# A change to a kernel

A Trainium2 kernel in raw Bass. Each change is traced through the code before it is run; then its result is given, and at the end why.

## The inputs

From the reference program:

~~~python
kernel_name = 'mk_xattn_ffn_d1_seqx_r4_72ed70'
~~~

The reference program's inputs, by name, type and shape:

~~~text
x: float32 [2, 1024, 256]
ctx_1024: float32 [2, 154, 256]
L0_xattn_Wq: float32 [256, 256]
L0_xattn_bq: float32 [256]
L0_xattn_Wkv: float32 [256, 512]
L0_xattn_bkv: float32 [512]
L0_xattn_Wo: float32 [256, 256]
L0_xattn_bo: float32 [256]
L0_ffn_Wg: float32 [256, 8]
L0_ffn_bg: float32 [8]
L0_ffn_W1: float32 [8, 256, 1024]
L0_ffn_b1: float32 [8, 1024]
L0_ffn_W2: float32 [8, 1024, 256]
L0_ffn_b2: float32 [8, 256]
~~~

## The kernel

This version passes the check below. Parts that the changes do not touch are left out, as marked.

~~~python
import math
from contextlib import ExitStack
import numpy as np
import concourse.bass as bass
from concourse import mybir
P = 128
B, NQ, NK, D = 2, 1024, 154, 256
H, DH = 16, 16
E, F = 8, 1024
NT = B * NQ // P
DC = D // P
FC = F // P
NP = H // 2
KW = 160
EXT = 2 * P
LIST = B * NQ + P
NBLK = (2 * B * NQ - E) // P + E
SPARE = NBLK - 2 * B * NQ // P
T1 = NT - 4
K1 = 2 * T1 - (E - 1)
WORDS = 3
XROWS = E * LIST + SPARE * P
ROW = 2 * D + 8
UNITS = E * 4
LAST = NT + 2
GROUPS = [(0, 3), (3, 3), (6, 2), (8, 3), (11, 3), (14, 2)]
NG = len(GROUPS)
NS = 5
NSTAGE = 4
EPS = 1e-5
KINK = NQ - NK
SX, SW = 2.0**8, 2.0**8
SCALE = 1 / math.sqrt(DH)
SQ, SK = 2.0**6 * SCALE, 2.0**8
S_SCORE = 2.0**14
S_ROW = 2.0**6
S_H = 2.0**6
SLOPES = [2.0 ** (-8.0 * (h + 1) / H) for h in range(H)]
R_BIAS, R_MAX, R_END = 48, 50, 64
C_ID = 0
C_IOTA = C_ID + P
C_BLK = C_IOTA + E
C_HALF = C_BLK + NBLK
C_MINUS = C_HALF + 1
C_MASK = C_MINUS + 1
C_SLOPE = C_MASK + 4
C_LE = C_SLOPE + NK
C_ROW = C_LE + E * E
C_POW = C_ROW + 1
C_END = C_POW + E
H_TRI, H_ONE = 0, P
H_BASE, H_SMALL = 2 * P, 2 * P + E
H_END = H_SMALL + P
N_KEYS = 352
K_END = 2 * N_KEYS + NP * 3 * P
A_WK, A_BK, A_BQ = 0, 512, 514
A_CTX, A_END = 770, 770 + DC * B * EXT
A_ONE = A_CTX + DC * EXT
V_W, V_B, V_CTX, V_END = 0, 512, 768, 768 + DC * B * P
O_W, O_WG, O_BG, O_B1, O_BO = 0, 512, 528, 536, 600
O_END = O_BO + D
# ... lines 62 to 106 left out
    def rows(w):
        return w.reshape(DC, P, -1).transpose(1, 0, 2).reshape(P, -1)
    def by_head(w):
        return w.reshape(-1, NP, 2, DH).transpose(0, 2, 3, 1).reshape(w.shape[0], D)
    def spread(v):
        return np.broadcast_to(v.reshape(1, -1), (P, v.size))
# ... lines 113 to 116 left out
    def by_key(keys):
        return keys.reshape(B, -1, DC, P).transpose(3, 0, 2, 1).reshape(P, -1)
# ... lines 119 to 132 left out
def program(nc, x, w1, w2, bias2, pack_a, wq, pack_v, pack_o, b_qk, c32_in, c16_in, kink_in, ids_in, q_rows, k_row, out):
    f32, f16, i32, u32 = mybir.dt.float32, mybir.dt.float16, mybir.dt.int32, mybir.dt.uint32
    ALU = mybir.AluOpType
    ACT = mybir.ActivationFunctionType
    AX = mybir.AxisListType
    ds = bass.ds
    xlist = nc.dram_tensor("xlist", [XROWS, ROW // 2], i32, kind="Internal").ap()
    kd = nc.dram_tensor("kd", [2, R_MAX, NP, B, NK], f16, kind="Internal").ap()
    qd = nc.dram_tensor("qd", [4, 2, R_END, NP, P], f16, kind="Internal").ap()
    md = nc.dram_tensor("md", [2, P, 32], f16, kind="Internal").ap()
    out_rows = out.rearrange("b n d -> (b n) d")
    x_rows = x.rearrange("b n d -> (b n) d")
    with ExitStack() as ctx:
        def sb(name, shape, dt):
            return ctx.enter_context(nc.sbuf_tensor(name, shape, dt))
        def sem(name):
            return ctx.enter_context(nc.semaphore(name))
        c32 = sb("c32", [P, C_END], f32)
        c16 = sb("c16", [P, H_END], f16)
        ids = sb("ids", [P, NT + 1], i32)
        wts = sb("wts", [P, E, 4, 2048], f16)
        stage = sb("stage", [P, NSTAGE, 1024], f32)
        late = sb("late", [P, O_END], f32)
        pad_rows = sb("pad_rows", [P, ROW], f16)
        sched_f = sb("sched_f", [P, 2, 2 * WORDS * E], f32)
        sched_i = sb("sched_i", [1, 2, NBLK + 1], i32)
        cnt_f = sb("cnt_f", [P, 4, E], f32)
        cnt_i = sb("cnt_i", [P, 3, E], i32)
        ident = c32[:, C_ID:C_ID + P]
        tri16 = c16[:, H_TRI:H_TRI + P]
        one16 = c16[:, H_ONE:H_ONE + P]
# ... lines 164 to 166 left out
        b1T = late[:, O_B1:O_B1 + E * FC]
# ... lines 168 to 170 left out
        def words(n):
            at[0] += n
            assert at[0] <= 11616
            return area[:, at[0] - n:at[0]]
# ... lines 175 to 185 left out
        pay = [spent[:, 4 * D + 4 * n:4 * D + 4 * (n + 1)] for n in range(4)]
        h32 = [ptu_w[:, n * F:(n + 1) * F] for n in range(2)]
        hh_ = [qs_w[:, n * F:(n + 1) * F].bitcast(f16).rearrange("p (s k) -> p s k", s=2) for n in range(2)]
        o_sb = sb("o_sb", [P, 512], f32)
        o32 = sb("o32", [P, D], f32)
        xn2 = sb("xn2", [P, D], f32)
        rows = sb("rows", [P, 2, ROW], f16)
        oT = sb("oT", [P, D], f32)
        x2T = sb("x2T", [P, D], f32)
        small = sb("small", [P, 8], f32)
        mx = sb("mx", [P, H], f32)
        nb16 = sb("nb16", [P, 32], f16)
        nbT = sb("nbT", [P, 2, 32], f16)
        rec = sb("rec", [P, H], f32)
        lg = sb("lg", [P, E], f32)
        m8 = sb("m8", [P, E], f32)
        e8 = sb("e8", [P, E], f32)
# ... lines 203 to 208 left out
        st1, mv1, rs1 = sb("st1", [P, 6], f32), sb("mv1", [P, 2], f32), sb("rs1", [P, 3], f32)
        st2, mv2, rs2 = sb("st2", [P, 6], f32), sb("mv2", [P, 2], f32), sb("rs2", [P, 2], f32)
        ysb = [spent[:, 2 * ROW + n * D:2 * ROW + (n + 1) * D] for n in range(2)]
        scratch = sb("scratch", [P, (NBLK - K1) * E], f32)
        done_f, d_f = sb("done_f", [P, E + 1], f32), sb("d_f", [P, E + 1], f32)
        d0_rows = sb("d0_rows", [P, 1], f32)
        wsel = sb("wsel", [P, 4, 2], f32)
        row_id = sb("row_id", [P, 4], i32)
        warm = sb("warm", [P, 1], f32)
        bk16, fold = sb("bk16", [H, 2 * DH], f32), sb("fold", [H, DH + 2], f32)
        bo_hl = sb("bo_hl", [2, D], f16)
        def region(e, half):
            return wts[:, e, 2 * half:2 * half + 2, :].rearrange("p a k -> p (a k)").bitcast(f32)
# ... lines 222 to 243 left out
        ps = ctx.enter_context(nc.psum_tensor("ps", [P, 8, 512], f32))
# ... lines 245 to 247 left out
        S = {n: sem(n) for n in """c_in c16_in a_in0 a_in1 wq_in v_in o_in bqk_in kink_in q_init z_kk z_vv z_vt z_pad z_nb z_cum padid list_init
            fold_d wkb_d bks_d k_ps kb_ps k32_d k_hi k_lo kb_d kb_hi kb_lo kd_w0 kd_w1 kk_init kk_in0 kk_in1 v_ps vt_d v_done
            x_in0 x_in1 x_in2 x_in3 x_in4 x_in5 x_in6 x_in7 x2_out
            w_stage0 w_stage1 w_stage2 w_stage3 w_hi w_lo0 w_lo1 w_lo2 w_lo3 bo_up bo_hi bo_lo
            st1_d mv1_d ve1_d rstd1 shift1 xn_d xnT_ps xnT_d q_ps q_hi q_lo qd_w0 qd_w1 qd_w2 qd_w3 q_in0 q_in1 q_in2 q_in3
            s_ps mx_d nb_d nbT_d md_w0 md_w1 m_in0 m_in1 m_in2 m_in3 st_ps p_done pv_d oe_d otr_ps rec_d o_norm oT_ps oT_d pr_ps x2_d
            st2_d mv2_d ve2_d rstd2 xn2_d xs_hi xs_lo x2T_ps x2T_d lg_ps lg_d m8_d mi_d nm_d e8_d oh_d sel_d
            cum_d rk_ps ohr_d pos_d gates tail_d scat0 scat1
            c1_ps cnt_ps z_done sched sched_done n_done pads b2_in
            xt_in0 xt_in1 xt_in2 xt_in3 h_ps_d h_done hh_hi hh_lo y_ps_d yb_d wa_d wb_d ex_d y_done added""".split()}
        s = type("Sems", (), S)
        def wait(eng, semaphore, value):
            if value > 0:
                eng.wait_ge(semaphore, value)
        def stages(i):
            return [i + n if 0 <= i + n < NT else None for n in (5, 4, 2, 0, -1, -2)]
        def first_row(t):
            return (t % B) * NQ + (t // B) * P
        def kink_of(t):
            n = t // B - (NQ // P - 2)
            return n if n >= 0 else None
        def weight_units(i):
            count = lambda j: 2 if 0 <= j < 15 or j == 16 else 0
            first = sum(count(j) for j in range(i))
            return list(range(first, first + count(i)))
# ... lines 273 to 277 left out
            return wts[:, e, lo, n * 1024:(n + 1) * 1024].rearrange("p (c k) -> p c k", c=4)
        def staged(u):
            return stage[:, u % NSTAGE, :].rearrange("p (c k) -> p c k", c=4)
        def experts(eng, phase):
            eng.wait_ge(s.sched_done, 2 * (phase + 1))
            _, words_ = nc.values_load_multi_w_load_instructions(sched_i[0:1, 1, WORDS * phase:WORDS * (phase + 1)], engines=[eng.engine],
                                                                 min_val=0, max_val=E ** E - 1,
                                                                 skip_runtime_bounds_check_because="eight numbers of no more than E - 1")
            return [(words_[k // E] >> (3 * (k % E))) & (E - 1) for k in range((K1, NBLK - K1)[phase])]
        def expert_at(t):
            return t if t < K1 else WORDS * E + t - K1
        def pad_lists(eng, which):
            eng.wait_ge(s.n_done, 1)
            eng.wait_ge(s.padid, 1)
            _, lengths = nc.values_load_multi_w_load_instructions(cnt_i[0:1, 0, which[0]:which[-1] + 1], engines=[eng.engine],
                                                                  min_val=0, max_val=B * NQ,
                                                                  skip_runtime_bounds_check_because="a list's length")
            for e, length in zip(which, lengths):
                eng.dma_start(xlist[ds(length + e * LIST, P), :], pad_rows[:].bitcast(i32)).then_inc(s.pads, 16)
        block = ctx.enter_context(nc.Block())
        @block.sync
        def _(sp):
            def load_x(t):
                if t >= 8:
                    sp.wait_ge(s.x2_out, 16 * (t - 7))
                    sp.wait_ge(s.xn2_d, t - 7)
                sp.dma_start(xr[:, t % 8, :], x_rows[ds(first_row(t), P), :]).then_inc(S[f"x_in{t % 8}"], 16)
            def store(t):
                sp.wait_ge(s.x2_d, t + 1)
                wait(sp, s.x2_out, 16 * t)
                sp.dma_start(out_rows[ds(first_row(t), P), :], xr[:, t % 8, :]).then_inc(s.x2_out, 16)
            def load_w(u):
                e, second, n, place = u // 4, u % 4 // 2, u % 2, u % NSTAGE
                wait(sp, S[f"w_lo{place}"], u // NSTAGE)
                if second:
                    sp.dma_start(staged(u), w2[e, n * 512:(n + 1) * 512, :].rearrange("(c p) d -> p c d", p=P)).then_inc(S[f"w_stage{place}"], 16)
                else:
                    sp.dma_start(stage[:, place, :], w1[e, n * P:(n + 1) * P, :]).then_inc(S[f"w_stage{place}"], 16)
# ... lines 316 to 324 left out
            def q_init_or_read(t):
                if t >= 4:
                    sp.wait_ge(S[f"q_in{t % 4}"], 16 * (t // 4))
# ... lines 328 to 339 left out
            def read_m(t):
                sp.wait_ge(S[f"md_w{t % 2}"], 16 * (t // 2 + 1))
                src = md[t % 2].rearrange("(j h n) t -> h n j t", j=4, h=4)[0:2]
                sp.dma_start(qs[R_MAX:R_MAX + 65:64, t % 4, :, :].rearrange("p n (j t) -> p n j t", j=4), src).then_inc(S[f"m_in{t % 4}"], 16)
# ... lines 344 to 454 left out
        def _(pool):
# ... lines 456 to 462 left out
            def pad_ids():
                pool.wait_ge(s.c16_in, 32)
                pool.wait_ge(s.z_pad, 1)
                pool.tensor_copy(pad_rows[:, 2 * D:2 * D + 2].bitcast(i32), ids[:, NT:NT + 1]).then_inc(s.padid, 1)
            def rstd1(t):
                pool.wait_ge(s.mv1_d, t + 1)
                wait(pool, s.xn_d, t)
                pool.tensor_scalar(rs1[:, 0:1], mv1[:, 1:2], EPS, 1.0, ALU.add, ALU.mult).then_inc(s.ve1_d, 1)
                pool.wait_ge(s.ve1_d, t + 1)
                pool.tensor_tensor(rs1[:, 1:2], rs1[:, 0:1], c32[:, C_HALF:C_HALF + 1], ALU.pow).then_inc(s.rstd1, 1)
                pool.wait_ge(s.rstd1, t + 1)
                pool.tensor_scalar(rs1[:, 2:3], mv1[:, 0:1], rs1[:, 1:2], -1.0, ALU.mult, ALU.mult).then_inc(s.shift1, 1)
            def rstd2(t):
                pool.wait_ge(s.mv2_d, t + 1)
                wait(pool, s.xn2_d, t)
                pool.tensor_scalar(rs2[:, 0:1], mv2[:, 1:2], EPS, 1.0 / (SX * SX), ALU.add, ALU.mult).then_inc(s.ve2_d, 1)
                pool.wait_ge(s.ve2_d, t + 1)
                pool.tensor_tensor(rs2[:, 1:2], rs2[:, 0:1], c32[:, C_HALF:C_HALF + 1], ALU.pow).then_inc(s.rstd2, 1)
            def least(t):
                pool.wait_ge(s.m8_d, t + 1)
                wait(pool, s.e8_d, t)
                pool.tensor_scalar(small[:, 0:1], m8[:, 0:1], -1.0, None, ALU.mult).then_inc(s.nm_d, 1)
            def chosen(t):
                pool.wait_ge(s.oh_d, t + 1)
                wait(pool, s.rk_ps, t)
                pool.tensor_tensor(sel[:], oh[:, 0, :], oh[:, 1, :], ALU.add).then_inc(s.sel_d, 1)
                pool.wait_ge(s.sel_d, t + 1)
                wait(pool, s.cum_d, t)
                pool.tensor_tensor(cum[:, (t + 1) % 2, :], cum[:, t % 2, :], sel[:], ALU.add).then_inc(s.cum_d, 1)
            def weights_of(t, q):
                words_ = rows[:, q, 2 * D:ROW]
                z, zsum = e8[:, 1:2], small[:, 1:2]
                pool.tensor_copy(words_[:, 0:2].bitcast(i32), ids[:, t:t + 1]).then_inc(s.tail_d, 1)
                pool.wait_ge(s.e8_d, t + 1)
                pool.tensor_scalar(small[:, 2:3], zsum, 1e-8, 1.0, ALU.mult, ALU.add).then_inc(s.gates, 1)
                pool.wait_ge(s.mi_d, t + 1)
                pool.tensor_copy(words_[:, 2:4].bitcast(f32), mi[:, 0:1]).then_inc(s.tail_d, 1)
                pool.wait_ge(s.gates, 4 * t + 1)
                pool.tensor_tensor(small[:, 3:4], small[:, 2:3], z, ALU.add).then_inc(s.gates, 1)
                pool.wait_ge(s.gates, 4 * t + 2)
                pool.tensor_tensor(small[:, 4:5], small[:, 3:4], c32[:, C_MINUS:C_MINUS + 1], ALU.pow).then_inc(s.gates, 1)
                pool.wait_ge(s.gates, 4 * t + 3)
                pool.tensor_tensor(words_[:, 6:8].bitcast(f32), small[:, 4:5], z, ALU.mult).then_inc(s.gates, 1)
                pool.wait_ge(s.gates, 4 * t + 4)
                pool.tensor_tensor(words_[:, 4:6].bitcast(f32), small[:, 4:5], words_[:, 6:8].bitcast(f32), ALU.subtract).then_inc(s.tail_d, 1)
            def rows_lo(t, q):
                pool.wait_ge(s.xs_hi, t + 1)
                pool.tensor_tensor(rows[:, q, D:2 * D], xn2[:], rows[:, q, 0:D], ALU.subtract).then_inc(s.xs_lo, 1)
            def dispatch(t, q):
                pool.wait_ge(s.xs_lo, t + 1)
                pool.wait_ge(s.tail_d, 3 * (t + 1))
                pool.wait_ge(s.pos_d, t + 1)
                for c in range(2):
                    pool.indirect_dma_start(
                        out=xlist, out_offset=bass.IndirectOffsetOnAxis(ap=pos[:, q, c:c + 1], axis=0),
                        in_=rows[:, q, :].bitcast(i32), in_offset=None).then_inc(S[f"scat{q}"], 16)
            def turn(i):
                f1, f2, sc, mt, b1, b2 = stages(i)
                if b2 is not None and b2 > 0:
                    dispatch(b2 - 1, (b2 - 1) % 2)
                if b2 is not None:
                    rows_lo(b2, b2 % 2)
                    least(b2)
                    chosen(b2)
                if f1 is not None:
                    rstd1(f1)
                if b2 is not None:
                    weights_of(b2, b2 % 2)
                if b1 is not None:
                    rstd2(b1)
                if i == 1:
                    pad_ids()
            def add_block(t):
                pool.wait_ge(s.y_done, t + 1)
                wait(pool, s.added, 16 * t)
                pool.indirect_dma_start(
                    out=out_rows, out_offset=bass.IndirectOffsetOnAxis(ap=row_id[:, t % 4:t % 4 + 1], axis=0),
                    in_=ysb[t % 2], in_offset=None, bounds_check=B * NQ - 1, oob_is_err=False,
                    compute_op=ALU.add).then_inc(s.added, 16)
            for t in range(5):
                rstd1(t)
            for i in range(NT):
                turn(i)
            turn(NT)
            dispatch(NT - 2, (NT - 2) % 2)
            pool.wait_ge(s.x2_out, 16 * NT)
            add_block(0)
            rows_lo(NT - 1, (NT - 1) % 2)
            least(NT - 1)
            chosen(NT - 1)
            add_block(1)
            weights_of(NT - 1, (NT - 1) % 2)
            dispatch(NT - 1, (NT - 1) % 2)
            for t in range(2, NBLK):
                add_block(t)
            pool.wait_ge(s.added, 16 * NBLK)
        @block.scalar
        def _(act):
            def split_w_hi(u):
# ... lines 562 to 568 left out
                if u == 4 * (E - 2):
                    act.wait_ge(s.v_done, 10)
                nc.scalar.activation(unit_place(u, 0), staged(u), ACT.Copy, scale=SW).then_inc(s.w_hi, 1)
            def exps(t, k):
                act.wait_ge(s.st_ps, NS * t + k + 1)
                wait(act, s.pv_d, 4 * (t - 1) + k)
                dst = ptt[:, t % 2, :] if k == 0 else ptu[:, k - 1, :]
                nc.scalar.activation(dst, ps[:, 3 + (NS * t + k) % 2, :], ACT.Exp, scale=1.0 / S_SCORE).then_inc(s.p_done, 1)
            def value(n):
                r, b = n // B, n % B
# ... lines 579 to 622 left out
            def output_out(t):
                act.wait_ge(s.pv_d, 4 * t + 4)
                wait(act, s.otr_ps, t)
                nc.scalar.copy(o_sb[:], o_ps).then_inc(s.oe_d, 1)
            def second_turned(t):
                act.wait_ge(s.x2T_ps, t + 1)
                wait(act, s.lg_ps, t)
                nc.scalar.copy(x2T[:], misc[:, 0:D]).then_inc(s.x2T_d, 1)
                wait(act, S[f"scat{t % 2}"], 32 * (t // 2))
                act.wait_ge(s.xn2_d, t + 1)
                nc.scalar.copy(rows[:, t % 2, 0:D], xn2[:]).then_inc(s.xs_hi, 1)
            def output_turned(t):
                act.wait_ge(s.oT_ps, t + 1)
                wait(act, s.pr_ps, t)
                nc.scalar.copy(oT[:], misc[:, 0:D]).then_inc(s.oT_d, 1)
            def residual_out(t):
                act.wait_ge(s.pr_ps, t + 1)
                nc.scalar.copy(xr[:, t % 8, :], misc[:, D:2 * D]).then_inc(s.x2_d, 1)
            def routing_exp(t):
                act.wait_ge(s.nm_d, t + 1)
                wait(act, s.tail_d, 3 * t)
                nc.scalar.activation(e8[:], m8[:], ACT.Exp, bias=small[:, 0:1], accum_out=small[:, 1:2]).then_inc(s.e8_d, 1)
            def normed1(t):
                act.wait_ge(s.shift1, t + 1)
                wait(act, s.xnT_ps, t)
                nc.scalar.activation(xn, xr[:, t % 8, :], ACT.Identity, bias=rs1[:, 2:3], scale=rs1[:, 1:2]).then_inc(s.xn_d, 1)
            def turned(t):
                act.wait_ge(s.xnT_ps, t + 1)
                wait(act, s.q_ps, t)
                nc.scalar.copy(xnT, q_ps[:, 0:D]).then_inc(s.xnT_d, 1)
            def query(t):
                act.wait_ge(s.q_ps, t + 1)
                if t >= 2:
                    act.wait_ge(S[f"qd_w{(t - 2) % 4}"], 48 * ((t - 2) // 4 + 1))
                nc.scalar.activation(q16[:, t % 2, 0, :], q_ps[:, D:2 * D], ACT.Copy, scale=SQ).then_inc(s.q_hi, 1)
            def key_hi(b):
                act.wait_ge(s.k32_d, 2 * (b + 1))
                nc.scalar.copy(k16[:, b, 0], k32[:, b]).then_inc(s.k_hi, 1)
            def bias_hi(b):
                act.wait_ge(s.kb_d, b + 1)
                nc.scalar.copy(kb16[:, b, 0], kb32[:, b]).then_inc(s.kb_hi, 1)
# ... lines 664 to 691 left out
            def gelu_half(k, e):
                t, m, par = k // 2, k % 2, k // 2 % 2
                act.wait_ge(s.h_ps_d, k + 1)
                wait(act, s.hh_lo, k - 3)
                for f in range(4):
                    c = 4 * m + f
                    last = nc.scalar.activation(h32[par][:, c * P:(c + 1) * P], h_ps[par][m][:, f * P:(f + 1) * P],
                                                ACT.Gelu_apprx_tanh, bias=b1T[:, ds(e[t] * FC + c, 1)], scale=1.0 / (SX * SW))
                last.then_inc(s.h_done, 1)
            output_out(NT - 1)
            act.wait_ge(s.o_in, 16)
            e = experts(act, 0)
            second_turned(NT - 2)
            routing_exp(NT - 2)
# ... lines 706 to 722 left out
        def _(dve):
            def norm1(t):
                dve.wait_ge(S[f"x_in{t % 8}"], 16 * (t // 8 + 1))
                wait(dve, s.mv1_d, t)
                dve.bn_stats(st1[:], xr[:, t % 8, :]).then_inc(s.st1_d, 1)
                dve.wait_ge(s.st1_d, t + 1)
                wait(dve, s.xn_d, t)
                dve.bn_aggr(mv1[:], st1[:]).then_inc(s.mv1_d, 1)
            def normed2(t):
                dve.wait_ge(s.rstd2, t + 1)
                wait(dve, s.x2T_ps, t)
                wait(dve, s.xs_hi, t)
                wait(dve, s.xs_lo, t)
                dve.tensor_scalar(xn2[:], xr[:, t % 8, :], mv2[:, 0:1], rs2[:, 1:2], ALU.subtract, ALU.mult).then_inc(s.xn2_d, 1)
            def query_lo(t):
                dve.wait_ge(s.q_hi, t + 1)
                dve.scalar_tensor_tensor(out=q16[:, t % 2, 1, :], in0=q_ps[:, D:2 * D], scalar=SQ, in1=q16[:, t % 2, 0, :],
                                         op0=ALU.mult, op1=ALU.subtract).then_inc(s.q_lo, 1)
# ... lines 741 to 759 left out
            def keys_out(b):
                for hh in range(2):
                    dve.wait_ge(s.k_ps, 2 * b + hh + 1)
                    dve.tensor_scalar(k32[:, b, hh], ps[:, hh, b * NK:(b + 1) * NK], SK, bk_s[:, hh:hh + 1], ALU.mult, ALU.add).then_inc(s.k32_d, 1)
# ... lines 764 to 781 left out
            def split_w_lo(u):
                dve.wait_ge(s.w_hi, u + 1)
                dve.scalar_tensor_tensor(out=unit_place(u, 1), in0=staged(u), scalar=SW, in1=unit_place(u, 0),
                                         op0=ALU.mult, op1=ALU.subtract).then_inc(S[f"w_lo{u % NSTAGE}"], 1)
# ... lines 786 to 793 left out
            def maxima(t, g):
                first, n = GROUPS[g]
                dve.wait_ge(s.s_ps, NG * t + g + 1)
                dve.tensor_reduce(mx[:, first:first + n], ps[:, (NG * t + g) % 3, 0:n * KW].rearrange("p (h k) -> p h k", h=n)[:, :, 0:NK],
                                  AX.X, ALU.max).then_inc(s.mx_d, 1)
            def output_normed(t):
                dve.wait_ge(s.otr_ps, t + 1)
                ov = o_ps.rearrange("p (h d) -> p h d", h=H)
                dve.reciprocal(rec[:], ov[:, :, DH]).then_inc(s.rec_d, 1)
                dve.wait_ge(s.rec_d, t + 1)
                wait(dve, s.oT_ps, t)
                dve.tensor_tensor(o32[:].rearrange("p (h d) -> p h d", h=H), ov[:, :, 0:DH],
                                  rec[:].unsqueeze(2).to_broadcast([P, H, DH]), ALU.mult).then_inc(s.o_norm, 1)
            def routed(t):
                dve.wait_ge(s.lg_ps, t + 1)
                dve.scalar_tensor_tensor(out=lg[:], in0=misc[:, 256:256 + E], scalar=1.0 / SX, in1=bg_bc, op0=ALU.mult,
                                         op1=ALU.add).then_inc(s.lg_d, 1)
                dve.wait_ge(s.lg_d, t + 1)
                wait(dve, s.e8_d, t)
                dve.max(m8[:], lg[:]).then_inc(s.m8_d, 1)
                dve.wait_ge(s.m8_d, t + 1)
                wait(dve, s.tail_d, 3 * t)
                dve.max_index(mi[:], m8[:], lg[:]).then_inc(s.mi_d, 1)
                dve.wait_ge(s.mi_d, t + 1)
                wait(dve, s.sel_d, t)
                wait(dve, s.ohr_d, t)
                dve.tensor_tensor(oh[:], c32[:, C_IOTA:C_IOTA + E].unsqueeze(1).to_broadcast([P, 2, E]),
                                  mi[:, 0:2].unsqueeze(2).to_broadcast([P, 2, E]), ALU.is_equal).then_inc(s.oh_d, 1)
            def residual(t):
                dve.wait_ge(s.x2_d, t + 1)
                wait(dve, s.mv2_d, t)
                dve.bn_stats(st2[:], xr[:, t % 8, :]).then_inc(s.st2_d, 1)
            def aggregated(t):
                dve.wait_ge(s.st2_d, t + 1)
                wait(dve, s.xn2_d, t)
                dve.bn_aggr(mv2[:], st2[:]).then_inc(s.mv2_d, 1)
            n_sched = [0]
            def then(ins):
                n_sched[0] += 1
                ins.then_inc(s.sched, 1)
                dve.wait_ge(s.sched, n_sched[0])
            blk = c32[:, C_BLK:C_BLK + NBLK]
            sums = scratch[:, 0:E * E].rearrange("p (e f) -> p e f", e=E)
            def summed(out_, of):
                then(dve.tensor_tensor(sums, c32[:, C_LE:C_LE + E * E].rearrange("p (e f) -> p e f", e=E),
                                       of.unsqueeze(1).to_broadcast([P, E, E]), ALU.mult))
                then(dve.tensor_reduce(out_, sums, AX.X, ALU.add))
            def ended_by(first, n, ends):
                phase = int(first > 0)
                ended = scratch[:, 0:n * E].rearrange("p (b e) -> p b e", e=E)
                expert = sched_f[:, 1, expert_at(first):expert_at(first) + n]
                groups = sched_f[0:1, 1, expert_at(first):expert_at(first) + WORDS * E].rearrange("p (w k) -> p w k", k=E)
                shifted = sched_f[0:1, 0, expert_at(first):expert_at(first) + WORDS * E].rearrange("p (w k) -> p w k", k=E)
                then(dve.tensor_tensor(ended, blk[:, 0:n].unsqueeze(2).to_broadcast([P, n, E]),
                                       ends.unsqueeze(1).to_broadcast([P, n, E]), ALU.is_ge))
                then(dve.tensor_reduce(expert, ended, AX.X, ALU.add))
                then(dve.tensor_scalar(expert, expert, float(E - 1), None, ALU.min))
                then(dve.tensor_tensor(shifted, groups, c32[0:1, C_POW:C_POW + E].unsqueeze(1).to_broadcast([1, WORDS, E]), ALU.mult))
                with nc.allow_low_precision(reason="whole numbers below 2^24"):
                    dve.tensor_reduce(sched_i[0:1, 1, WORDS * phase:WORDS * (phase + 1)], shifted, AX.X, ALU.add).then_inc(s.sched_done, 1)
            def rows_of(first, n, gain, more=None):
                ended = scratch[:, 0:n * E].rearrange("p (b e) -> p b e", e=E)
                gained = sched_f[:, 0, expert_at(first):expert_at(first) + n]
                then(dve.tensor_tensor(ended, ended, gain.unsqueeze(1).to_broadcast([P, n, E]), ALU.mult))
                then(dve.tensor_reduce(gained, ended, AX.X, ALU.add))
                if more is not None:
                    then(dve.tensor_scalar(gained, gained, more, None, ALU.add))
                dve.scalar_tensor_tensor(out=sched_i[0:1, 0, first:first + n], in0=blk[0:1, 0:n], scalar=float(P), in1=gained[0:1, :],
                                         op0=ALU.mult, op1=ALU.add).then_inc(s.sched_done, 1)
            def full_blocks():
                dve.memset(done_f[:], 0.0).then_inc(s.z_done, 1)
                dve.memset(d_f[:], 0.0).then_inc(s.z_done, 1)
                dve.memset(sched_f[:], 0.0).then_inc(s.z_done, 1)
                dve.wait_ge(s.c1_ps, 1)
                then(dve.tensor_copy(cnt_i[:, 1, :], ps[:, 0, 0:E]))
# ... lines 869 to 871 left out
            def first_schedule():
                dve.wait_ge(s.z_done, 3)
                then(dve.tensor_scalar(cnt_f[:, 3, :], cnt_f[:, 1, :], -float(P), float(LIST), ALU.mult, ALU.add))
                ended_by(0, K1, cnt_f[:, 2, :])
                dve.wait_ge(s.sched_done, 1)
                rows_of(0, K1, cnt_f[:, 3, :])
                then(dve.tensor_scalar(done_f[:, 1:E + 1], cnt_f[:, 2, :], float(K1), None, ALU.min))
                then(dve.tensor_tensor(d_f[:, 0:E], done_f[:, 1:E + 1], done_f[:, 0:E], ALU.subtract))
            def lengths():
                dve.wait_ge(s.cnt_ps, 1)
                then(dve.tensor_copy(cnt_i[:, 0, :], misc[:, 0:E]))
                dve.tensor_scalar(cnt_f[:, 0, :], misc[:, 0:E], float(P - 1), None, ALU.add).then_inc(s.n_done, 1)
# ... lines 884 to 901 left out
            def turn(i):
# ... lines 903 to 921 left out
                if b2 is not None:
                    routed(b2)
                if i == NT - 2:
                    first_schedule()
                if sc is not None:
                    maxima(sc, 3)
                if f1 is not None:
                    norm1(f1)
                for u in earlier[1:2] if i < NT - 1 else []:
                    split_w_lo(u)
                if sc is not None:
                    maxima(sc, 4)
                for u in units[0:1]:
# ... lines 935 to 945 left out
            def positions(t):
                dve.wait_ge(s.rk_ps, t + 1)
                dve.wait_ge(s.oh_d, t + 1)
                dve.tensor_tensor(ohr[:], oh[:], misc[:, 264:264 + E].unsqueeze(1).to_broadcast([P, 2, E]), ALU.mult).then_inc(s.ohr_d, 1)
                dve.wait_ge(s.ohr_d, t + 1)
                wait(dve, S[f"scat{t % 2}"], 32 * (t // 2))
                with nc.allow_low_precision(reason="whole numbers below 2^24"):
                    dve.tensor_reduce(pos[:, t % 2, :], ohr[:], AX.X, ALU.add).then_inc(s.pos_d, 1)
# ... lines 954 to 983 left out
            def split_h(k):
                t, m, par = k // 2, k % 2, k // 2 % 2
                cols = slice(m * 512, (m + 1) * 512)
                dve.wait_ge(s.h_done, k + 1)
                wait(dve, s.y_ps_d, t - 1)
                dve.tensor_scalar(hh_[par][:, 0, cols], h32[par][:, cols], S_H, None, ALU.mult).then_inc(s.hh_hi, 1)
                dve.wait_ge(s.hh_hi, k + 1)
                dve.scalar_tensor_tensor(out=hh_[par][:, 1, cols], in0=h32[par][:, cols], scalar=S_H, in1=hh_[par][:, 0, cols],
                                         op0=ALU.mult, op1=ALU.subtract).then_inc(s.hh_lo, 1)
            def extract(t):
                slot = t % 4
                dve.wait_ge(S[f"xt_in{slot}"], 32 * (t // 4 + 1))
                wait(dve, s.y_done, t - 3)
                dve.scalar_tensor_tensor(out=wsel[:, slot, 0:1], in0=pay[slot][:, 1:2], scalar=sched_f[:, 1, expert_at(t):expert_at(t) + 1],
                                         in1=pay[slot][:, 2:3], op0=ALU.is_equal, op1=ALU.mult).then_inc(s.wa_d, 1)
                wait(dve, s.added, 16 * (t - 3))
                dve.tensor_copy(row_id[:, slot:slot + 1], pay[slot][:, 0:1].bitcast(i32)).then_inc(s.wb_d, 1)
                dve.wait_ge(s.wa_d, t + 1)
                dve.tensor_tensor(wsel[:, slot, 1:2], wsel[:, slot, 0:1], pay[slot][:, 3:4], ALU.add).then_inc(s.ex_d, 1)
            def weigh(t, e):
                par = t % 2
                dve.wait_ge(s.y_ps_d, t + 1)
                wait(dve, s.added, 16 * (t - 1))
                dve.scalar_tensor_tensor(out=ysb[par], in0=y_ps[par][:, 0:D], scalar=1.0 / (S_H * SW), in1=b2bc[:, ds(e * D, D)],
                                         op0=ALU.mult, op1=ALU.add).then_inc(s.yb_d, 1)
                dve.wait_ge(s.yb_d, 2 * t + 1)
                dve.scalar_tensor_tensor(out=ysb[par], in0=y_ps[par][:, D:2 * D], scalar=1.0 / (S_H * SW), in1=ysb[par],
                                         op0=ALU.mult, op1=ALU.add).then_inc(s.yb_d, 1)
                dve.wait_ge(s.yb_d, 2 * t + 2)
                dve.wait_ge(s.ex_d, t + 1)
                dve.tensor_scalar(ysb[par], ysb[par], wsel[:, t % 4, 1:2], None, ALU.mult).then_inc(s.y_done, 1)
            positions(NT - 3)
            normed2(NT - 2)
            output_normed(NT - 1)
            routed(NT - 2)
            e = experts(dve, 0)
            for k in range(2 * NBLK + 4):
                if k < 2 * NBLK:
                    split_h(k)
                if k % 2 and k < 2 * NBLK:
                    extract(k // 2)
                if k == 2:
# ... lines 1026 to 1028 left out
                    positions(NT - 2)
                    normed2(NT - 1)
                    dve.wait_ge(s.b2_in, 16)
                if k % 2 == 0 and k >= 4:
                    if k == 2 * K1 + 4:
                        e = e + experts(dve, 1)
                    weigh(k // 2 - 2, e[k // 2 - 2])
                if k == 5:
                    routed(NT - 1)
                if k == 7:
                    positions(NT - 1)
                if k == 9:
                    split_w_lo(UNITS - 2)
                if k == 11:
                    split_w_lo(UNITS - 1)
                if k == 13:
# ... lines 1045 to 1057 left out
        def _(pe):
            def mm(out_, lhsT, rhs, start, stop, skip=False):
                return nc.tensor.matmul(out_, lhsT, rhs, start=start, stop=stop, skip_group_check=skip)
            THREE = ((0, 0), (0, 1), (1, 0))
# ... lines 1062 to 1098 left out
            def diagonal(p, n):
                at_ = 2 * N_KEYS + (3 * p + n) * P
                return kinks[:, at_:at_ + P]
# ... lines 1102 to 1174 left out
            def second_turned(t):
                pe.wait_ge(s.xn2_d, t + 1)
                wait(pe, s.ohr_d, t)
                for c in range(DC):
                    last = nc.tensor.transpose(misc[:, c * P:(c + 1) * P], xn2[:, c * P:(c + 1) * P], ident)
                last.then_inc(s.x2T_ps, 1)
            def output_turned(t):
                pe.wait_ge(s.oe_d, t + 1)
                for g in range(4):
                    last = nc.tensor.transpose(o_ps[:, g * P:(g + 1) * P], o_sb[:, g * P:(g + 1) * P], ident)
                last.then_inc(s.otr_ps, 1)
# ... lines 1186 to 1289 left out
            def up(k, f, w1e):
                t, m, par = k // 2, k % 2, k // 2 % 2
                if f == 0 and m == 0:
                    pe.wait_ge(S[f"xt_in{t % 4}"], 32 * (t // 4 + 1))
                if f == 0 and m == 1 and k >= 3:
                    wait(pe, s.yb_d, 2 * ((k - 3) // 2 - 1))
                c8 = 4 * m + f
                for c in range(DC):
                    for a, z in THREE:
                        last = mm(h_ps[par][m][:, f * P:(f + 1) * P], w1e[:, a, c * F + c8 * P:c * F + (c8 + 1) * P],
                                  xT[t % 4][:, (2 * z + c) * P:(2 * z + c + 1) * P],
                                  c == 0 and (a, z) == (0, 0), c == 1 and (a, z) == (1, 0))
                if f == 3:
                    last.then_inc(s.h_ps_d, 1)
            def down(k, f, w2e):
                t, c, par = k // 2, 4 * (k % 2) + f, k // 2 % 2
                if c == 0 and k + 3 >= 2 * NBLK:
                    wait(pe, s.yb_d, 2 * (t - 1))
                if f == 0:
                    pe.wait_ge(s.hh_lo, k + 1)
                mm(y_ps[par], hh_[par][:, 0, c * P:(c + 1) * P], w2e[:, 2 * c * D:2 * (c + 1) * D], c == 0, False)
                last = mm(y_ps[par][:, 0:D], hh_[par][:, 1, c * P:(c + 1) * P], w2e[:, 2 * c * D:(2 * c + 1) * D], False, c == FC - 1)
                if c == FC - 1:
                    last.then_inc(s.y_ps_d, 1)
            def drained(k):
                if k == 0:
                    logits(NT - 2)
                if k == 1:
                    output_back(NT - 1)
                if k == 2:
                    output_product(NT - 1)
                if k == 3:
                    ranked(NT - 2)
                if k == 4:
                    second_turned(NT - 1)
                if k == 5:
                    logits(NT - 1)
                if k == 7:
                    ranked(NT - 1)
                if k == 10:
                    pe.wait_ge(s.cum_d, NT)
                    pe.wait_ge(s.ohr_d, NT)
                    mm(misc[:, 0:E], one16, cum[:, NT % 2, :], True, True).then_inc(s.cnt_ps, 1)
            for n in range(NSTAGE):
                pe.wait_ge(S[f"w_lo{n}"], (UNITS - 2 - n + NSTAGE - 1) // NSTAGE)
            e = experts(pe, 0)
            output_turned(NT - 1)
            second_turned(NT - 2)
            for k in range(2 * NBLK + 3):
                if k == 2 * K1:
                    e = e + experts(pe, 1)
                if k == 2 * (K1 - T1 + 1) + 3:
                    for n in range(NSTAGE):
                        pe.wait_ge(S[f"w_lo{n}"], UNITS // NSTAGE)
                ahead, here = k < 2 * NBLK, k >= 3
                if ahead:
                    w1e = wts[:, ds(e[k // 2], 1), 0:2, :].rearrange("p o a k -> p (o a) k")
                if here:
                    w2e = wts[:, ds(e[(k - 3) // 2], 1), 2:4, :].rearrange("p o a k -> p (o a k)")
                for f in range(4):
                    if ahead:
                        up(k, f, w1e)
                    if here:
                        down(k - 3, f, w2e)
                    if f == 1 and k % 2 and k // 2 + 1 in range(1, len(e)):
                        pe.lower_val(e[k // 2 + 1])
                drained(k)
_NAMES = ["x", "w1", "w2", "b2", "pack_a", "wq", "pack_v", "pack_o", "b_qk"]
def kernel(**inputs):
    import concourse.bacc as bacc
    from concourse.bass_utils import run_bass_kernel_spmd
    nc = bacc.Bacc("TRN2", target_bir_lowering=False, num_devices=1)
    arrays, args = {}, []
    given = laid_out({n: np.asarray(a) for n, a in inputs.items()})
    for name, a in [(n, given[n]) for n in _NAMES] + list(constants().items()):
        arrays[f"in_{name}"] = a
        args.append(nc.dram_tensor(f"in_{name}", a.shape, mybir.dt.from_np(a.dtype), kind="ExternalInput").ap())
    args.append(nc.dram_tensor("out_0", (B, NQ, D), mybir.dt.float32, kind="ExternalOutput").ap())
    program(nc, *args)
    result = run_bass_kernel_spmd(nc, [arrays], core_ids=[0])
    return result.results[0]["out_0"]
~~~

## The check

Each version is built for the chip and then run in the instruction-level simulator with its race detector on. The run must end, and the outputs must be finite and agree with the reference within bounds. A version can fail by a data race, a semaphore race, a deadlock, NaN or inf, wrong values, a read of memory that it has not written, or a refusal by the build. The simulator fills memory that was never written with NaN and refuses most reads of bytes that still belong to an earlier tile.

## Change 1, to the kernel above

~~~diff
--- before.py
+++ after.py
@@ -18,7 +18,7 @@
 SPARE = NBLK - 2 * B * NQ // P
 T1 = NT - 4
 K1 = 2 * T1 - (E - 1)
-WORDS = 3
+FIVE, WORDS = 5, 5
 XROWS = E * LIST + SPARE * P
 ROW = 2 * D + 8
 UNITS = E * 4
@@ -154,7 +154,7 @@
         stage = sb("stage", [P, NSTAGE, 1024], f32)
         late = sb("late", [P, O_END], f32)
         pad_rows = sb("pad_rows", [P, ROW], f16)
-        sched_f = sb("sched_f", [P, 2, 2 * WORDS * E], f32)
+        sched_f = sb("sched_f", [P, 2, 2 * WORDS * FIVE], f32)
         sched_i = sb("sched_i", [1, 2, NBLK + 1], i32)
         cnt_f = sb("cnt_f", [P, 4, E], f32)
         cnt_i = sb("cnt_i", [P, 3, E], i32)
@@ -192,7 +192,7 @@
         rows = sb("rows", [P, 2, ROW], f16)
         oT = sb("oT", [P, D], f32)
         x2T = sb("x2T", [P, D], f32)
-        small = sb("small", [P, 8], f32)
+        small = sb("small", [P, 1], f32)
         mx = sb("mx", [P, H], f32)
         nb16 = sb("nb16", [P, 32], f16)
         nbT = sb("nbT", [P, 2, 32], f16)
@@ -212,7 +212,7 @@
         scratch = sb("scratch", [P, (NBLK - K1) * E], f32)
         done_f, d_f = sb("done_f", [P, E + 1], f32), sb("d_f", [P, E + 1], f32)
         d0_rows = sb("d0_rows", [P, 1], f32)
-        wsel = sb("wsel", [P, 4, 2], f32)
+        wsel = sb("wsel", [P, 4, 4], f32)
         row_id = sb("row_id", [P, 4], i32)
         warm = sb("warm", [P, 1], f32)
         bk16, fold = sb("bk16", [H, 2 * DH], f32), sb("fold", [H, DH + 2], f32)
@@ -252,9 +252,9 @@
             st1_d mv1_d ve1_d rstd1 shift1 xn_d xnT_ps xnT_d q_ps q_hi q_lo qd_w0 qd_w1 qd_w2 qd_w3 q_in0 q_in1 q_in2 q_in3
             s_ps mx_d nb_d nbT_d md_w0 md_w1 m_in0 m_in1 m_in2 m_in3 st_ps p_done pv_d oe_d otr_ps rec_d o_norm oT_ps oT_d pr_ps x2_d
             st2_d mv2_d ve2_d rstd2 xn2_d xs_hi xs_lo x2T_ps x2T_d lg_ps lg_d m8_d mi_d nm_d e8_d oh_d sel_d
-            cum_d rk_ps ohr_d pos_d gates tail_d scat0 scat1
+            cum_d rk_ps ohr_d pos_d tail_d scat0 scat1
             c1_ps cnt_ps z_done sched sched_done n_done pads b2_in
-            xt_in0 xt_in1 xt_in2 xt_in3 h_ps_d h_done hh_hi hh_lo y_ps_d yb_d wa_d wb_d ex_d y_done added""".split()}
+            xt_in0 xt_in1 xt_in2 xt_in3 h_ps_d h_done hh_hi hh_lo y_ps_d yb_d wa_d wb_d wc_d wd_d we_d ex_d y_done added""".split()}
         s = type("Sems", (), S)
         def wait(eng, semaphore, value):
             if value > 0:
@@ -281,11 +281,13 @@
         def experts(eng, phase):
             eng.wait_ge(s.sched_done, 2 * (phase + 1))
             _, words_ = nc.values_load_multi_w_load_instructions(sched_i[0:1, 1, WORDS * phase:WORDS * (phase + 1)], engines=[eng.engine],
-                                                                 min_val=0, max_val=E ** E - 1,
-                                                                 skip_runtime_bounds_check_because="eight numbers of no more than E - 1")
-            return [(words_[k // E] >> (3 * (k % E))) & (E - 1) for k in range((K1, NBLK - K1)[phase])]
+                                                                 min_val=0, max_val=E ** FIVE - 1,
+                                                                 skip_runtime_bounds_check_because="five numbers of no more than E - 1")
+            return [(words_[k // FIVE], k % FIVE) for k in range((K1, NBLK - K1)[phase])]
+        def number(place):
+            return (place[0] >> (3 * place[1])) & (E - 1)
         def expert_at(t):
-            return t if t < K1 else WORDS * E + t - K1
+            return t if t < K1 else WORDS * FIVE + t - K1
         def pad_lists(eng, which):
             eng.wait_ge(s.n_done, 1)
             eng.wait_ge(s.padid, 1)
@@ -489,25 +491,14 @@
                 pool.wait_ge(s.sel_d, t + 1)
                 wait(pool, s.cum_d, t)
                 pool.tensor_tensor(cum[:, (t + 1) % 2, :], cum[:, t % 2, :], sel[:], ALU.add).then_inc(s.cum_d, 1)
-            def weights_of(t, q):
+            def tail_of(t, q):
                 words_ = rows[:, q, 2 * D:ROW]
-                z, zsum = e8[:, 1:2], small[:, 1:2]
+                wait(pool, S[f"scat{q}"], 32 * (t // 2))
                 pool.tensor_copy(words_[:, 0:2].bitcast(i32), ids[:, t:t + 1]).then_inc(s.tail_d, 1)
-                pool.wait_ge(s.e8_d, t + 1)
-                pool.tensor_scalar(small[:, 2:3], zsum, 1e-8, 1.0, ALU.mult, ALU.add).then_inc(s.gates, 1)
                 pool.wait_ge(s.mi_d, t + 1)
                 pool.tensor_copy(words_[:, 2:4].bitcast(f32), mi[:, 0:1]).then_inc(s.tail_d, 1)
-                pool.wait_ge(s.gates, 4 * t + 1)
-                pool.tensor_tensor(small[:, 3:4], small[:, 2:3], z, ALU.add).then_inc(s.gates, 1)
-                pool.wait_ge(s.gates, 4 * t + 2)
-                pool.tensor_tensor(small[:, 4:5], small[:, 3:4], c32[:, C_MINUS:C_MINUS + 1], ALU.pow).then_inc(s.gates, 1)
-                pool.wait_ge(s.gates, 4 * t + 3)
-                pool.tensor_tensor(words_[:, 6:8].bitcast(f32), small[:, 4:5], z, ALU.mult).then_inc(s.gates, 1)
-                pool.wait_ge(s.gates, 4 * t + 4)
-                pool.tensor_tensor(words_[:, 4:6].bitcast(f32), small[:, 4:5], words_[:, 6:8].bitcast(f32), ALU.subtract).then_inc(s.tail_d, 1)
-            def rows_lo(t, q):
-                pool.wait_ge(s.xs_hi, t + 1)
-                pool.tensor_tensor(rows[:, q, D:2 * D], xn2[:], rows[:, q, 0:D], ALU.subtract).then_inc(s.xs_lo, 1)
+                pool.wait_ge(s.e8_d, t + 1)
+                pool.tensor_copy(words_[:, 4:6].bitcast(f32), e8[:, 1:2]).then_inc(s.tail_d, 1)
             def dispatch(t, q):
                 pool.wait_ge(s.xs_lo, t + 1)
                 pool.wait_ge(s.tail_d, 3 * (t + 1))
@@ -521,13 +512,12 @@
                 if b2 is not None and b2 > 0:
                     dispatch(b2 - 1, (b2 - 1) % 2)
                 if b2 is not None:
-                    rows_lo(b2, b2 % 2)
                     least(b2)
                     chosen(b2)
                 if f1 is not None:
                     rstd1(f1)
                 if b2 is not None:
-                    weights_of(b2, b2 % 2)
+                    tail_of(b2, b2 % 2)
                 if b1 is not None:
                     rstd2(b1)
                 if i == 1:
@@ -547,11 +537,10 @@
             dispatch(NT - 2, (NT - 2) % 2)
             pool.wait_ge(s.x2_out, 16 * NT)
             add_block(0)
-            rows_lo(NT - 1, (NT - 1) % 2)
             least(NT - 1)
             chosen(NT - 1)
             add_block(1)
-            weights_of(NT - 1, (NT - 1) % 2)
+            tail_of(NT - 1, (NT - 1) % 2)
             dispatch(NT - 1, (NT - 1) % 2)
             for t in range(2, NBLK):
                 add_block(t)
@@ -641,7 +630,9 @@
             def routing_exp(t):
                 act.wait_ge(s.nm_d, t + 1)
                 wait(act, s.tail_d, 3 * t)
-                nc.scalar.activation(e8[:], m8[:], ACT.Exp, bias=small[:, 0:1], accum_out=small[:, 1:2]).then_inc(s.e8_d, 1)
+                wait(act, S[f"scat{t % 2}"], 32 * (t // 2))
+                nc.scalar.activation(e8[:], m8[:], ACT.Exp, bias=small[:, 0:1],
+                                     accum_out=rows[:, t % 2, ROW - 2:ROW].bitcast(f32)).then_inc(s.e8_d, 1)
             def normed1(t):
                 act.wait_ge(s.shift1, t + 1)
                 wait(act, s.xnT_ps, t)
@@ -696,7 +687,7 @@
                 for f in range(4):
                     c = 4 * m + f
                     last = nc.scalar.activation(h32[par][:, c * P:(c + 1) * P], h_ps[par][m][:, f * P:(f + 1) * P],
-                                                ACT.Gelu_apprx_tanh, bias=b1T[:, ds(e[t] * FC + c, 1)], scale=1.0 / (SX * SW))
+                                                ACT.Gelu_apprx_tanh, bias=b1T[:, ds(number(e[t]) * FC + c, 1)], scale=1.0 / (SX * SW))
                 last.then_inc(s.h_done, 1)
             output_out(NT - 1)
             act.wait_ge(s.o_in, 16)
@@ -819,6 +810,10 @@
                 wait(dve, s.ohr_d, t)
                 dve.tensor_tensor(oh[:], c32[:, C_IOTA:C_IOTA + E].unsqueeze(1).to_broadcast([P, 2, E]),
                                   mi[:, 0:2].unsqueeze(2).to_broadcast([P, 2, E]), ALU.is_equal).then_inc(s.oh_d, 1)
+            def rows_lo(t, q):
+                dve.wait_ge(s.xs_hi, t + 1)
+                wait(dve, S[f"scat{q}"], 32 * (t // 2))
+                dve.tensor_tensor(rows[:, q, D:2 * D], xn2[:], rows[:, q, 0:D], ALU.subtract).then_inc(s.xs_lo, 1)
             def residual(t):
                 dve.wait_ge(s.x2_d, t + 1)
                 wait(dve, s.mv2_d, t)
@@ -842,13 +837,13 @@
                 phase = int(first > 0)
                 ended = scratch[:, 0:n * E].rearrange("p (b e) -> p b e", e=E)
                 expert = sched_f[:, 1, expert_at(first):expert_at(first) + n]
-                groups = sched_f[0:1, 1, expert_at(first):expert_at(first) + WORDS * E].rearrange("p (w k) -> p w k", k=E)
-                shifted = sched_f[0:1, 0, expert_at(first):expert_at(first) + WORDS * E].rearrange("p (w k) -> p w k", k=E)
+                groups = sched_f[0:1, 1, expert_at(first):expert_at(first) + WORDS * FIVE].rearrange("p (w k) -> p w k", k=FIVE)
+                shifted = sched_f[0:1, 0, expert_at(first):expert_at(first) + WORDS * FIVE].rearrange("p (w k) -> p w k", k=FIVE)
                 then(dve.tensor_tensor(ended, blk[:, 0:n].unsqueeze(2).to_broadcast([P, n, E]),
                                        ends.unsqueeze(1).to_broadcast([P, n, E]), ALU.is_ge))
                 then(dve.tensor_reduce(expert, ended, AX.X, ALU.add))
                 then(dve.tensor_scalar(expert, expert, float(E - 1), None, ALU.min))
-                then(dve.tensor_tensor(shifted, groups, c32[0:1, C_POW:C_POW + E].unsqueeze(1).to_broadcast([1, WORDS, E]), ALU.mult))
+                then(dve.tensor_tensor(shifted, groups, c32[0:1, C_POW:C_POW + FIVE].unsqueeze(1).to_broadcast([1, WORDS, FIVE]), ALU.mult))
                 with nc.allow_low_precision(reason="whole numbers below 2^24"):
                     dve.tensor_reduce(sched_i[0:1, 1, WORDS * phase:WORDS * (phase + 1)], shifted, AX.X, ALU.add).then_inc(s.sched_done, 1)
             def rows_of(first, n, gain, more=None):
@@ -925,6 +920,8 @@
                     first_schedule()
                 if sc is not None:
                     maxima(sc, 3)
+                if b2 is not None:
+                    rows_lo(b2, b2 % 2)
                 if f1 is not None:
                     norm1(f1)
                 for u in earlier[1:2] if i < NT - 1 else []:
@@ -994,12 +991,19 @@
                 slot = t % 4
                 dve.wait_ge(S[f"xt_in{slot}"], 32 * (t // 4 + 1))
                 wait(dve, s.y_done, t - 3)
-                dve.scalar_tensor_tensor(out=wsel[:, slot, 0:1], in0=pay[slot][:, 1:2], scalar=sched_f[:, 1, expert_at(t):expert_at(t) + 1],
-                                         in1=pay[slot][:, 2:3], op0=ALU.is_equal, op1=ALU.mult).then_inc(s.wa_d, 1)
+                first, z, zsum = (pay[slot][:, n:n + 1] for n in (1, 2, 3))
+                dve.tensor_scalar(wsel[:, slot, 0:1], zsum, 1e-8, 1.0, ALU.mult, ALU.add).then_inc(s.wa_d, 1)
+                dve.scalar_tensor_tensor(out=wsel[:, slot, 3:4], in0=first, scalar=sched_f[:, 1, expert_at(t):expert_at(t) + 1], in1=z,
+                                         op0=ALU.is_equal, op1=ALU.max).then_inc(s.we_d, 1)
+                dve.wait_ge(s.wa_d, t + 1)
+                dve.tensor_tensor(wsel[:, slot, 1:2], wsel[:, slot, 0:1], z, ALU.add).then_inc(s.wc_d, 1)
                 wait(dve, s.added, 16 * (t - 3))
                 dve.tensor_copy(row_id[:, slot:slot + 1], pay[slot][:, 0:1].bitcast(i32)).then_inc(s.wb_d, 1)
-                dve.wait_ge(s.wa_d, t + 1)
-                dve.tensor_tensor(wsel[:, slot, 1:2], wsel[:, slot, 0:1], pay[slot][:, 3:4], ALU.add).then_inc(s.ex_d, 1)
+                dve.wait_ge(s.wc_d, t + 1)
+                dve.reciprocal(wsel[:, slot, 2:3], wsel[:, slot, 1:2]).then_inc(s.wd_d, 1)
+                dve.wait_ge(s.wd_d, t + 1)
+                dve.wait_ge(s.we_d, t + 1)
+                dve.tensor_tensor(wsel[:, slot, 0:1], wsel[:, slot, 2:3], wsel[:, slot, 3:4], ALU.mult).then_inc(s.ex_d, 1)
             def weigh(t, e):
                 par = t % 2
                 dve.wait_ge(s.y_ps_d, t + 1)
@@ -1011,11 +1015,12 @@
                                          op0=ALU.mult, op1=ALU.add).then_inc(s.yb_d, 1)
                 dve.wait_ge(s.yb_d, 2 * t + 2)
                 dve.wait_ge(s.ex_d, t + 1)
-                dve.tensor_scalar(ysb[par], ysb[par], wsel[:, t % 4, 1:2], None, ALU.mult).then_inc(s.y_done, 1)
+                dve.tensor_scalar(ysb[par], ysb[par], wsel[:, t % 4, 0:1], None, ALU.mult).then_inc(s.y_done, 1)
             positions(NT - 3)
             normed2(NT - 2)
             output_normed(NT - 1)
             routed(NT - 2)
+            rows_lo(NT - 2, (NT - 2) % 2)
             e = experts(dve, 0)
             for k in range(2 * NBLK + 4):
                 if k < 2 * NBLK:
@@ -1032,9 +1037,10 @@
                 if k % 2 == 0 and k >= 4:
                     if k == 2 * K1 + 4:
                         e = e + experts(dve, 1)
-                    weigh(k // 2 - 2, e[k // 2 - 2])
+                    weigh(k // 2 - 2, number(e[k // 2 - 2]))
                 if k == 5:
                     routed(NT - 1)
+                    rows_lo(NT - 1, (NT - 1) % 2)
                 if k == 7:
                     positions(NT - 1)
                 if k == 9:
@@ -1332,27 +1338,33 @@
                     mm(misc[:, 0:E], one16, cum[:, NT % 2, :], True, True).then_inc(s.cnt_ps, 1)
             for n in range(NSTAGE):
                 pe.wait_ge(S[f"w_lo{n}"], (UNITS - 2 - n + NSTAGE - 1) // NSTAGE)
-            e = experts(pe, 0)
+            def masked(places):
+                return [(word & ((E - 1) << (3 * k)), k) for word, k in places]
+            def weights(place):
+                value_, k = place
+                return wts.rearrange("p e a k -> p (e a k)").rearrange("p (n s) -> p n s", s=8192 >> (3 * k))[
+                    :, ds(value_, E ** k), :].rearrange("p n s -> p (n s)").rearrange("p (a k) -> p a k", a=4)
+            e = masked(experts(pe, 0))
             output_turned(NT - 1)
             second_turned(NT - 2)
             for k in range(2 * NBLK + 3):
                 if k == 2 * K1:
-                    e = e + experts(pe, 1)
+                    e = e + masked(experts(pe, 1))
                 if k == 2 * (K1 - T1 + 1) + 3:
                     for n in range(NSTAGE):
                         pe.wait_ge(S[f"w_lo{n}"], UNITS // NSTAGE)
                 ahead, here = k < 2 * NBLK, k >= 3
                 if ahead:
-                    w1e = wts[:, ds(e[k // 2], 1), 0:2, :].rearrange("p o a k -> p (o a) k")
+                    w1e = weights(e[k // 2])[:, 0:2, :]
                 if here:
-                    w2e = wts[:, ds(e[(k - 3) // 2], 1), 2:4, :].rearrange("p o a k -> p (o a k)")
+                    w2e = weights(e[(k - 3) // 2])[:, 2:4, :].rearrange("p a k -> p (a k)")
                 for f in range(4):
                     if ahead:
                         up(k, f, w1e)
                     if here:
                         down(k - 3, f, w2e)
                     if f == 1 and k % 2 and k // 2 + 1 in range(1, len(e)):
-                        pe.lower_val(e[k // 2 + 1])
+                        pe.lower_val(e[k // 2 + 1][0])
                 drained(k)
 _NAMES = ["x", "w1", "w2", "b2", "pack_a", "wq", "pack_v", "pack_o", "b_qk"]
 def kernel(**inputs):
~~~

### Trace

**Step 1. The diff by hunk.**
- `WORDS` 3 → 5, new `FIVE = 5`; `sched_f` last dimension 48 → 50.
- `small` 8 → 1 columns, `wsel` 2 → 4 columns per slot.
- Semaphore `gates` goes; `wc_d wd_d we_d` come.
- `experts` returns (word, place) pairs; `number` unpacks; `expert_at` uses 25 as the second base.
- Pool: `weights_of` becomes `tail_of`; `rows_lo` leaves Pool.
- Scalar: `routing_exp` sends its accumulator to `rows[:, t % 2, ROW-2:ROW]`; gelu uses `number`.
- Vector: `rows_lo` added; `ended_by` groups by five; `extract` forms the gate; `weigh` reads `wsel` column 0.
- PE: `masked`, `weights` and a new `lower_val` operand.

**Step 2. Schedule sizes.** NT = 16, T1 = 12, K1 = 24 - 7 = 17, NBLK = 4088 // 128 + 8 = 39. The phases hold 17 and 22 blocks; 5 words of 5 hold 25. Phase 0 uses columns 0..24, experts in 0..16. Phase 1 starts at `expert_at(17)` = 25, experts in 25..46, groups to 49, inside 50. The tails 17..24 and 47..49 are zero through `dve.memset(sched_f[:], 0.0)`, with `dve.wait_ge(s.z_done, 3)`. Words go to `sched_i` columns 0..4 and 5..9 of 40.

**Step 3. Does packing match unpacking?** `shifted` multiplies place k by `C_POW + k`. Contents of `constants` are left out, but the old unpacking `>> (3 * (k % E))` of that table fixes the power as 8^k. The largest sum is 32767, exact in fp32. Block 0 is word 0 place 0; block 12 is word 2 place 2; block 16 is word 3 place 1; block 38 is phase-1 index 21, word 4 place 1. `rows_of` later overwrites the row that held `shifted`, after `dve.wait_ge(s.sched_done, 1)` in phase 0. The second phase's caller is partly left out. No mismatch appears.

**Step 4. PE weight view.** `word & (7 << 3k)` equals expert · 8^k. The view has s = 8192 >> 3k: 8192, 1024, 128, 16, 2. For k = 4 and expert 7 the start is 28672, the count 4096, ending at 32768 = 65536 / 2. The offset in elements is 28672 · 2 = 57344 = 7 · 8192. For k = 0 it is 7 · 8192 with count 1. The merged row is 8192 fp16, split to [4, 2048]; `[:, 0:2, :]` matches the old w1e and `[:, 2:4, :]` flattened to 4096 matches w2e. All steps stay inside a partition, with dim 0 stepping one row. The range the builder derives for an AND is not shown; the true maximum is in bounds. `lower_val` gets element `[0]`, the masked value that `ds` uses.

**Step 5. The row tail.** ROW = 520; columns 518:520 as f32 form the fourth word, at byte 1036 of a 1040-byte row, 4-byte aligned. The words are id, first expert, z, sum, read as `pay` 0, 1, 2, 3. Scalar may write SBUF. Is the sum there before the scatter? `tail_of` has `pool.wait_ge(s.e8_d, t + 1)` before its third `tail_d`, and `dispatch` waits for `3 * (t + 1)`. That orders it.

**Step 6. Reuse of `rows`.** Two scatters of 16 per tile give 32 on `scat{t % 2}`. For t = 2 every writer needs 32: Scalar's copy in `second_turned`, `routing_exp`, `tail_of` and `rows_lo` each wait `32 * (t // 2)`. For t = 15 it is 224, seven completed tiles. The removed Pool wait on `xs_hi` used to cover the tail writes; the explicit scat wait replaces it. Dispatch t cannot issue before these writes, so no later increment can fill the count.

**Step 7. `rows_lo` on Vector.** It reads `xn2`, which the same engine wrote. The Trainium skill says program order on this engine does not make a read after write safe. `xs_hi` closes it: Scalar waited for `xn2_d` before that copy. `normed2` waits `xs_lo` before overwriting `xn2`, and Scalar's next write of the half row waits for scat, issued after `xs_lo`.

**Step 8. Could Vector wait on itself?** `normed2(t)` needs `xs_lo` at t, so `rows_lo(t-1)` must come earlier. Most of `turn` is left out. The printed tail runs `positions(NT - 3)`, `normed2(NT - 2)`, `routed(NT - 2)`, `rows_lo(NT - 2)`, and `routed(b2)` precedes `rows_lo(b2)` in `turn`. Since `routed(t)` depends on `normed2(t)` through the logits, `normed2(b2)` is before it. Pool's `rstd2(b1)` ends its turn, which fits `normed2` one turn later. `normed2(NT-1)` is at k = 3, after `rows_lo(NT-2)`.

**Step 9. Could `xs_hi` be stuck?** `routed(b2)` already needs `lg_ps`, hence `x2T_d`, and the `xs_hi` copy follows it after only scat and `xn2_d`. The scat value needs `dispatch(b2-2)`, at the start of Pool's preceding turn, whose `positions` ran in Vector's preceding turn. For the last tile, `rows_lo(15)` at k = 5 needs `dispatch(13)`, issued in Pool's `turn(NT)`, before any `add_block`. There is no cycle.

**Step 10. Gate arithmetic.** Old: first gate 1/(1 + 1e-8·sum + z), second the same times z. New column 0 is 1e-8·sum + 1, column 1 adds z, column 2 is its reciprocal, column 3 is max(is-first, z). As z = exp(second - max) ≤ 1, the first choice gives 1 and the other z. Column 0 then takes the product, equal to the old result. If a pad row holds zeros, the divisor is 1 and nothing infinite appears.

**Step 11. Order in `extract`.** Each read of a column follows `wa_d`, `wc_d`, `wd_d` or `we_d` at t + 1. The second write of column 0 follows `wd_d`, which follows `wc_d`, the reader of column 0. Slot reuse waits `y_done` at t - 3: for t = 4 that is 1, the reader `weigh(0)`. `load_block` is left out; `ex_d` now comes after every read of pay words 1 to 3, and word 0 keeps `wb_d`.

**Step 12. Other waits.** `e8` is overwritten only after `tail_d` 3t, covering the z copy; `mi` likewise. No printed line uses `small` beyond column 0.

**Step 13. Space.** In declared sizes `sched_f` adds 16 bytes, `wsel` 32, and `small` drops 28: net +20 bytes. The printed tensors alone come close to 208 KiB and others are left out, so the full total cannot be formed. Semaphores rise by two. Two more loaded words per phase add register use; the Trainium skill does not give the limit.

**Step 14. Weighing.** No fault follows from the printed lines. The riskiest new access is Scalar's accumulator write into the row buffer that the scatter DMA reads; its scat wait and `tail_of`'s `e8_d` wait close it. What remains is tight SBUF, the builder's bound for the masked index, and the unseen parts of `turn`. The forecast is a pass.

Verdict before the run: it passes the check (chance of passing: 83 in 100).

### Result

The version passed the check.

## Why change 1 passed

A near version failed with a data race:

~~~text
RaceCondition: Single-core race (core 0)
WRITE(rows) without proper synchronization with prior op READ(rows) that updates scat1 to 128, but this WRITE only waited on scat1 >= 96. The prior op is SDMA packets on SWDGE queue 0 (qPoolDynamic) engines 0,1,2,3,4,5,6,7,8,9,10,11,12,13,14,15 (#15 on engine 0).
Prior Instruction I-1549 :  PL DMACopy out=[dt.int32@xlist_set:[[260, 18304], [1, 260]]] in=[dt.int32@rows_set+260:[[520, 128], [1, 260]], dt.int32@pos_set+3:[[4, 128], [1, 1]], R[Pool_last_index_1547]] queue=qPoolDynamic mode=Copy oob_is_err=True cce_op=AluOpType.bypass single_packet=False ant_dge_precooked=False  update:S[scat1]+=16
[cut]
~~~

From that version to this one:

~~~diff
--- before.py
+++ after.py
@@ -494,4 +494,5 @@
             def tail_of(t, q):
                 words_ = rows[:, q, 2 * D:ROW]
+                wait(pool, S[f"scat{q}"], 32 * (t // 2))
                 pool.tensor_copy(words_[:, 0:2].bitcast(i32), ids[:, t:t + 1]).then_inc(s.tail_d, 1)
                 pool.wait_ge(s.mi_d, t + 1)
~~~

The change most easily breaks at the reuse of the row tail. `rows_lo` left Pool and took its `pool.wait_ge(s.xs_hi, t + 1)` with it. Scalar had waited on `scat` before that increment, so it covered the tail writes. `least` and `chosen` do not replace it, because Scalar's `x2T_d` copy stands before its scat wait. The added `wait(pool, S[f"scat{q}"], 32 * (t // 2))` does.

The near version lacks only that line. Its message names a scatter from `rows_set+260` with `pos_set+3`, so slot 1 and the second list. It brings `scat1` to 128, which is tile 7. The write knew only 96. The message is cut before the writer, which is likely `tail_of` of tile 9, needing 32 * (9 // 2) = 128.

The code explains why tile 9 is the one. With b2 = i - 2 and f1 = i + 5, `rstd1(f1)` waits for `mv1_d`. Vector raises it in `norm1`, after `rows_lo(b2)` and its scat wait. That covers tiles up to 8, where f1 = 15. At i = 11 f1 is None and the chain ends.

The rule is in the message: an instruction's write over bytes that a DMA reads needs proper synchronization with that read, here a wait for the DMA's full count. The DMA page likewise makes the full increment the completion signal.

The trace in hindsight. The forecast was right. Step 6 decided it: it noted the lost `xs_hi` wait and the scat wait that replaces it, though not that an indirect chain covers tiles up to 8.

Step 8 is false in "Pool's `rstd2(b1)` ends its turn": at i = 1 `pad_ids()` follows. Step 13's "The printed tensors alone come close to 208 KiB" holds only with `area` counted: the tensors whose allocation is printed sum to about 162 KiB. The allocation of `area` is left out, and the printed bound `at[0] <= 11616` would add about 45 KiB if its words are fp32.

Steps 8 and 9 guessed at Vector's `turn`, step 3 at `constants` and the second phase's caller, step 10 at pad rows, and step 11 at `load_block`. The pass settles, for the build and simulator, the space, the masked index, register use and the absence of a deadlock. The chip was not run.

To carry over. When an instruction moves to another engine, list what the wait that left with it also ordered for the writes staying behind, and check the last tiles, where an optional pipeline stage that supplied an indirect order has ended.
